# Rescheduling of the next batch's layer norm and of the normalised-input transposes within the beat pipeline

A Trainium2 kernel in raw Bass, reviewed for correctness before it was run.

## The reference

~~~python
import numpy as np
import jax
import jax.numpy as jnp
def _softmax(x, axis=-1):
    return jax.nn.softmax(x, axis=axis)
def _gelu(x):
    return jax.nn.gelu(x, approximate=True)
def _silu(x):
    return jax.nn.silu(x)
def _sigmoid(x):
    return jax.nn.sigmoid(x)
def _layernorm(x, axis=-1, eps=1e-05):
    m = jnp.mean(x, axis=axis, keepdims=True)
    v = jnp.var(x, axis=axis, keepdims=True)
    return (x - m) / jnp.sqrt(v + eps)
def _scatter_add(tgt, idx, src, axis=0):
    return tgt.at[idx].add(src)
def _segment_sum(src, seg, n):
    return jax.ops.segment_sum(src, seg, n)
kernel_name = 'mk_recurrent_d1_jaxref_r4_6f8e87'
def setup_inputs(seed: int=0):
    np.random.seed(seed)
    _w = jnp.asarray
    def _L0_attn_setup():
        import jax, jax.numpy as jnp
        import numpy as np
        B, N, H = (1, 1024, 512)
        NH, HD = (16, H // 16)
        WINDOW = 1024
        EPS = 1e-06
        THETA = 10000.0
        NEG = -1e+30
        def rmsnorm(x, w):
            var = jnp.mean(jnp.square(x.astype(jnp.float32)), axis=-1, keepdims=True)
            return (x * jax.lax.rsqrt(var + EPS)).astype(w.dtype) * w
        def rotate_half(x):
            x1, x2 = (x[..., :x.shape[-1] // 2], x[..., x.shape[-1] // 2:])
            return jnp.concatenate((-x2, x1), axis=-1)
        key = jax.random.key(seed)
        k1, k2, k3 = jax.random.split(key, 3)
        x = jax.random.normal(k1, (B, N, H), dtype=jnp.float32)
        w_qkv = jax.random.normal(k2, (H, 3 * H), dtype=jnp.float32) * (1.0 / np.sqrt(H))
        w_out = jax.random.normal(k3, (H, H), dtype=jnp.float32) * (1.0 / np.sqrt(H))
        q_gamma = jnp.ones((HD,), dtype=jnp.float32)
        k_gamma = jnp.ones((HD,), dtype=jnp.float32)
        return {'x': x, 'w_qkv': w_qkv, 'w_out': w_out, 'q_gamma': q_gamma, 'k_gamma': k_gamma}
    _L0_attn_in = _L0_attn_setup()
    def _L0_ffn_setup():
        import jax, jax.numpy as jnp
        import numpy as np
        DIM = 512
        HID = 1408
        ZERO_POINT = 128.0
        def _qlinear(x, wq, scale):
            W = (wq.astype(jnp.float32) - ZERO_POINT) * scale[:, None]
            return jnp.einsum('bsd,hd->bsh', x, W)
        key = jax.random.key(seed)
        ks = jax.random.split(key, 7)
        B, S = (4, 512)
        sg = jax.random.uniform(ks[1], (HID,)) * (0.02 / np.sqrt(DIM)) + 0.0001
        su = jax.random.uniform(ks[3], (HID,)) * (0.02 / np.sqrt(DIM)) + 0.0001
        sd = jax.random.uniform(ks[5], (DIM,)) * (0.02 / np.sqrt(HID)) + 0.0001
        return {'x': jax.random.normal(ks[0], (B, S, DIM), dtype=jnp.float32), 'wq_gate': jax.random.randint(ks[2], (HID, DIM), 0, 64, dtype=jnp.int32), 's_gate': sg, 'wq_up': jax.random.randint(ks[4], (HID, DIM), 0, 64, dtype=jnp.int32), 's_up': su, 'wq_down': jax.random.randint(ks[6], (DIM, HID), 0, 64, dtype=jnp.int32), 's_down': sd}
    _L0_ffn_in = _L0_ffn_setup()
    _d = {'L0_attn_x': _L0_attn_in['x'], 'L0_attn_w_qkv': _L0_attn_in['w_qkv'], 'L0_attn_w_out': _L0_attn_in['w_out'], 'L0_attn_q_gamma': _L0_attn_in['q_gamma'], 'L0_attn_k_gamma': _L0_attn_in['k_gamma'], 'L0_ffn_wq_gate': _L0_ffn_in['wq_gate'], 'L0_ffn_s_gate': _L0_ffn_in['s_gate'], 'L0_ffn_wq_up': _L0_ffn_in['wq_up'], 'L0_ffn_s_up': _L0_ffn_in['s_up'], 'L0_ffn_wq_down': _L0_ffn_in['wq_down'], 'L0_ffn_s_down': _L0_ffn_in['s_down']}
    _x0 = _d['L0_attn_x']
    _d['L0_attn_x'] = jax.random.normal(jax.random.fold_in(jax.random.key(seed), 1), (4, 512, 512), dtype=_x0.dtype)
    del _x0
    return _d
def reference(L0_attn_x, L0_attn_w_qkv, L0_attn_w_out, L0_attn_q_gamma, L0_attn_k_gamma, L0_ffn_wq_gate, L0_ffn_s_gate, L0_ffn_wq_up, L0_ffn_s_up, L0_ffn_wq_down, L0_ffn_s_down):
    def _L0_attn_ref(x, w_qkv, w_out, q_gamma, k_gamma):
        import jax, jax.numpy as jnp
        import numpy as np
        B, N, H = (1, 1024, 512)
        NH, HD = (16, H // 16)
        WINDOW = 1024
        EPS = 1e-06
        THETA = 10000.0
        NEG = -1e+30
        def rmsnorm(x, w):
            var = jnp.mean(jnp.square(x.astype(jnp.float32)), axis=-1, keepdims=True)
            return (x * jax.lax.rsqrt(var + EPS)).astype(w.dtype) * w
        def rotate_half(x):
            x1, x2 = (x[..., :x.shape[-1] // 2], x[..., x.shape[-1] // 2:])
            return jnp.concatenate((-x2, x1), axis=-1)
        b, n, _ = x.shape
        qkv = jnp.einsum('bnh,hm->bnm', x, w_qkv)
        q, k, v = jnp.split(qkv, 3, axis=-1)
        q = q.reshape(b, n, NH, HD).transpose(0, 2, 1, 3)
        k = k.reshape(b, n, NH, HD).transpose(0, 2, 1, 3)
        v = v.reshape(b, n, NH, HD).transpose(0, 2, 1, 3)
        q = rmsnorm(q, q_gamma)
        k = rmsnorm(k, k_gamma)
        inv_freq = 1.0 / THETA ** (jnp.arange(0, HD, 2, dtype=jnp.float32) / HD)
        t = jnp.arange(n, dtype=jnp.float32)
        freqs = t[:, None] * inv_freq[None, :]
        emb = jnp.concatenate((freqs, freqs), axis=-1)
        cos = jnp.cos(emb)[None, None, :, :]
        sin = jnp.sin(emb)[None, None, :, :]
        q = q * cos + rotate_half(q) * sin
        k = k * cos + rotate_half(k) * sin
        kv_len = k.shape[-2]
        q_idx = jnp.arange(n)[:, None] + (kv_len - n)
        k_idx = jnp.arange(kv_len)[None, :]
        mask = (q_idx >= k_idx) & (q_idx - k_idx <= WINDOW)
        scores = jnp.einsum('bhqd,bhkd->bhqk', q, k) / np.sqrt(HD)
        scores = jnp.where(mask[None, None, :, :], scores, NEG)
        attn = jax.nn.softmax(scores, axis=-1)
        out = jnp.einsum('bhqk,bhkd->bhqd', attn, v)
        out = out.transpose(0, 2, 1, 3).reshape(b, n, H)
        return jnp.einsum('bnh,hm->bnm', out, w_out)
    def _L0_ffn_ref(x, wq_gate, s_gate, wq_up, s_up, wq_down, s_down):
        import jax, jax.numpy as jnp
        import numpy as np
        DIM = 512
        HID = 1408
        ZERO_POINT = 128.0
        def _qlinear(x, wq, scale):
            W = (wq.astype(jnp.float32) - ZERO_POINT) * scale[:, None]
            return jnp.einsum('bsd,hd->bsh', x, W)
        gate = _qlinear(x, wq_gate, s_gate)
        gate = jax.nn.silu(gate)
        up = _qlinear(x, wq_up, s_up)
        return _qlinear(gate * up, wq_down, s_down)
    x = L0_attn_x
    xn = _layernorm(x, axis=-1)
    s = _L0_attn_ref(xn, L0_attn_w_qkv, L0_attn_w_out, L0_attn_q_gamma, L0_attn_k_gamma)
    g = _silu(_L0_ffn_ref(xn, L0_ffn_wq_gate, L0_ffn_s_gate, L0_ffn_wq_up, L0_ffn_s_up, L0_ffn_wq_down, L0_ffn_s_down))
    x = x + s * g
    return x
_drawn_inputs = setup_inputs
def setup_inputs(seed=0):
    import zlib
    import numpy as np
    out = dict(_drawn_inputs(seed))
    spreads = {'L0_attn_q_gamma': (1.0, 0.6), 'L0_attn_k_gamma': (1.0, 0.6)}
    factors = {'L0_attn_w_qkv': 8.0,
     'L0_attn_w_out': 8.0,
     'L0_ffn_s_gate': 8.0,
     'L0_ffn_s_up': 8.0,
     'L0_ffn_s_down': 8.0}
    for name, (base, spread) in spreads.items():
        noise = np.random.default_rng([zlib.crc32(name.encode()), seed]).standard_normal(out[name].shape)
        drawn = base * np.exp(spread * noise) if base else spread * noise
        out[name] = jnp.asarray(drawn.astype(out[name].dtype))
    for name, factor in factors.items():
        out[name] = (out[name] * factor).astype(out[name].dtype)
    return out
~~~

## The kernel before

This version passed the check below.

Parts that the change does not touch are left out, as marked.

~~~python
from contextlib import ExitStack
import numpy as np
import concourse.bass as bass
from concourse import mybir
ALU = mybir.AluOpType
ACT = mybir.ActivationFunctionType
AX = mybir.AxisListType
F32 = mybir.dt.float32
F32R = mybir.dt.float32r
BF16 = mybir.dt.bfloat16
I32 = mybir.dt.int32
B, N, H = 4, 512, 512
NH = 16
HD = H // NH
P = 128
TB = N // P
KT = H // P
G = 4
HG = NH // G
GC = HG * HD
HID = 1408
MT = HID // P
LN_EPS, RMS_EPS, THETA, NEG, ZERO = 1e-5, 1e-6, 10000.0, -1e30, 128.0
SCALE = 1.0 / float(np.sqrt(HD))
VW = 2 * HD + 1
KS = 3 * HD
VR = 4
ST_OPS = [[(0, 0, 512)], [(1, 0, 384), (3, 384, 128)], [(2, 0, 256)]]
TURN = ()
SM_OPS = [[(0, 1, 2, 3)], [(0, 1), (2, 3)], [(0,), (1,), (2,), (3,)], [(0,), (1,), TURN, (2,), (3,)]]
SM_BASE = [sum(len(o) for o in SM_OPS[:t]) for t in range(TB)]
SM_UNIT = sum(len(o) for o in SM_OPS)
NOP = len(ST_OPS)
ST_W = [sum(o[2] for o in ops) for ops in ST_OPS]
ST_AT = [sum(ST_W[:e]) for e in range(NOP)]
UO = HG * NOP
# ... lines 37 to 45 left out
def build(nc, x, w_qkv, w_out, q_gamma, k_gamma, w_gate, s_gate, w_up, s_up, w_down, s_down,
          cos_tab, sin_tab, ident, ident_b, mask_s, mask_t, s_dram, rd_dram, xnt_dram, out):
    top = ExitStack()
    with top:
        def sem(name):
            return top.enter_context(nc.semaphore(name))
        def tiles(stack):
            def sb(name, shape, dt=F32):
                return stack.enter_context(nc.sbuf_tensor(name, shape, dt))
            return sb
        psum = [top.enter_context(nc.psum_tensor(f"bank{n}", [P, 512], F32)) for n in range(8)]
        QKV_PS, X_PS, W_PS, ST_PS, PV_PS = psum[0:2], psum[2:4], psum[4], psum[5:7], psum[7]
        GU_PS, DN_PS = psum[0:4], psum[4:8]
        pa = ExitStack()
        sb = tiles(pa)
        wq_h = sb("wq_h", [P, KT, G * 3 * GC], F32R)
        wq_l = sb("wq_l", [P, KT, G * 3 * GC], F32R)
        wo_h = sb("wo_h", [P, KT, H], F32R)
        wo_l = sb("wo_l", [P, KT, H], F32R)
        xnt_h = sb("xnt_h", [P, KT, N], F32R)
        xnt_l = sb("xnt_l", [P, KT, N], F32R)
        xr = sb("xr", [P, TB, H])
        with ExitStack() as early:
            stage = tiles(early)("stage", [P, KT, G * 3 * GC + H])
        on_h = sb("on_h", [P, G, N], F32R)
        on_l = sb("on_l", [P, G, N], F32R)
        oh = sb("oh", [P, N])
        ol = sb("ol", [P, N])
        rdb = sb("rdb", [P, N])
        on = sb("on", [P, N])
        oraw = sb("oraw", [VW, HG, N])
        s_sb = sb("s_sb", [P, 2, H])
        den16 = sb("den16", [P, HG * TB])
        rd16 = sb("rd16", [P, HG * TB])
        idf = sb("idf", [P, P])
        idr = sb("idr", [P, P], F32R)
        idb = sb("idb", [P, P], BF16)
        msk_s = sb("msk_s", [P, P], BF16)
        msk_t = sb("msk_t", [P, P], BF16)
        gam = sb("gam", [P, 2, HD])
        cg = sb("cg", [P, TB, 2, HD])
        sg = sb("sg", [P, TB, 2, HD])
        half = sb("half", [P, 8])
        st6 = sb("st6", [P, 2, 8])
        mv = sb("mv", [P, 2, 8])
        ve = sb("ve", [P, 2, 8])
        rstd = sb("rstd", [P, 2, 8])
        sq = sb("sq", [P, 2, 2 * HG, HD + 1])
        ss = sb("ss", [P, 2, 8])
        rr = sb("rr", [P, 2, 8])
        qn = sb("qn", [P, 2, 2, HG, HD])
        ra = sb("ra", [P, 1, 2, HG, HD])
        rb = sb("rb", [P, 1, 2, HG, HD])
        ctab, stab = rb[:, 0, 0], rb[:, 0, 1]
        qp = sb("qp", [P, 2, 2 * GC])
        tt = sb("tt", [P, 2, HG, 6, HD], F32R)
        qst = sb("qst", [P, 2, HG, N], F32R)
        kst = sb("kst", [P, 2, HG, N], F32R)
        va = sb("va", [P, VR, TB, HG, VW], F32R)
        mx = sb("mx", [P, HG * TB])
        mrow0 = sb("mrow0", [TB, P], F32R)
        mrow = sb("mrow", [(HG - 1) * TB, P], F32R)
        pf = sb("pf", [P, sum(ST_W)])
        ph = sb("ph", [P, sum(ST_W)], F32R)
        pl = sb("pl", [P, sum(ST_W)], F32R)
        pa.close()
        pbs = ExitStack()
        sb = tiles(pbs)
        wgu = sb("wgu", [P, MT, KT, 2 * P], F32R)
        scales = sb("scales", [P, 2 * KT * G * 3 * GC - MT * KT * 2 * P])
        sgu = scales[:, 0:2 * MT].rearrange("p (a m) -> p a m", a=2)
        sdb = scales[:, 2 * MT:2 * MT + H]
        yt = sb("yt", [P, 2, H])
        gt = sb("gt", [P, 2, H])
        res = sb("res", [P, 2, H])
        spare = sb("spare", [P, 2, H])
        held = sb("held", [P, 2 * KT * N + TB * H])
        xs = sb("xs", [P, TB, 2, H])
        held2 = sb("held2", [P, 4 * N + HG * N + 2 * H + 2 * HG * TB])
        wd = sb("wd", [P, MT, H], F32R)
        ht_h = sb("ht_h", [P, MT, N], F32R)
        ht_l = sb("ht_l", [P, MT, N], F32R)
        gs = sb("gs", [P, 2, N])
        hf = sb("hf", [P, 2, N])
        pbs.close()
        id_in, c_in = sem("id_in"), sem("c_in")
        w_in = [sem(f"w_in{g}") for g in range(G + 1)]
        w_hi, w_lo = sem("w_hi"), sem("w_lo")
        idr_ok, ones_ok, tab_c, tab_ok = sem("idr_ok"), sem("ones_ok"), sem("tab_c"), sem("tab_ok")
        x_in = [sem(f"x_in{t}") for t in range(TB)]
        ln_s, ln_a, ln_v, ln_r = sem("ln_s"), sem("ln_a"), sem("ln_v"), sem("ln_r")
        xn_ok, xt_full, xt_hi, xt_lo = sem("xn_ok"), sem("xt_full"), sem("xt_hi"), sem("xt_lo")
        xs_out = sem("xs_out")
        qkv_full, sq_ok, vh_ok, ss_ok, rr_ok = (sem(n) for n in ("qkv_full", "sq_ok", "vh_ok", "ss_ok", "rr_ok"))
        qn_ok, vl_ok, rope_ok, qp_ok = (sem(n) for n in ("qn_ok", "vl_ok", "rope_ok", "qp_ok"))
        th_ok, tl_ok, tq_full, tk_full = (sem(n) for n in ("th_ok", "tl_ok", "tq_full", "tk_full"))
        tq_ev, tk_ev = sem("tq_ev"), sem("tk_ev")
        sm_full, sm_ok, mt_full, mt_ok, m_in = (sem(n) for n in ("sm_full", "sm_ok", "mt_full", "mt_ok", "m_in"))
        m0_in = sem("m0_in")
        st_full, p_ok, pl_ok, pv_ok, o_ev = (sem(n) for n in ("st_full", "p_ok", "pl_ok", "pv_ok", "o_ev"))
        og_in, d_in, rd_ok, rd_out, rb_in = (sem(n) for n in ("og_in", "d_in", "rd_ok", "rd_out", "rb_in"))
        os_ok, on_ok, onh_ok, onl_ok = (sem(n) for n in ("os_ok", "on_ok", "onh_ok", "onl_ok"))
        wo_full, s_ev = sem("wo_full"), sem("s_ev")
        s_out = [sem("s_out0"), sem("s_out1")]
        ws_in = [sem("ws_in0"), sem("ws_in1")]
        wc_ok, wd_ok, c2_in, xb_in = sem("wc_ok"), sem("wd_ok"), sem("c2_in"), sem("xb_in")
        gu_full, gs_ok, hf_ok, hh_ok, hl_ok = (sem(n) for n in ("gu_full", "gs_ok", "hf_ok", "hh_ok", "hl_ok"))
        dn_full, y_ok, g_ok, sgx_ok, res_ok = (sem(n) for n in ("dn_full", "y_ok", "g_ok", "sgx_ok", "res_ok"))
        xs_in = [sem(f"xs_in{t}") for t in range(TB)]
        r_out = [sem("r_out0"), sem("r_out1")]
        block = top.enter_context(nc.Block())
        def run_beats(eng, beat):
            for c in range(-8, 12):
                beat(0, c)
            with eng.Fori(0, B - 2) as r:
                for c in range(12, 28):
                    beat(r, c)
            for c in range(-4, 17):
                beat(B - 1, c)
        LAST = B * G - 1
        O_HIGH, O_PROJ = 4, 5
        STORE_AT = (2, 4, 7, 10)
        EARLY = 7
        def there(index, count):
            return not isinstance(index, int) or 0 <= index < count
        SM_A, SM_B, SM_C = [(0,), (0,), (0,), (0, 1)], [(), (1,), (1,), (3,)], [(), (), (2, 3), (4,)]
        SM_T = [(), (), (), (2,)]
        NB = B * G * TB
        def at(c, first):
            d, t = divmod(c - first, 16)
            return (d, t) if t < TB else (0, None)
        def ln_at(r, c):
            if isinstance(r, int) and r == 0 and c < TB - 8:
                return 0, c + 8
            b, t = r + 1 + (c + 3) // 16, {13: 0, 14: 1, 0: 2, 1: 3}.get(c % 16)
            return (b, t) if there(b, B) else (b, None)
        def sm_count(r, c):
            return SM_UNIT * 4 * r + SM_UNIT * (c // 4) + SM_BASE[c % 4]
        def load_x(eng, b, t):
            eng.dma_start(xr[:, t, :], x[b, t * P:(t + 1) * P, :]
                          if isinstance(b, int) else
                          x[bass.ds(b, 1), t * P:(t + 1) * P, :].rearrange("o p d -> (o p) d")
                          ).then_inc(x_in[t], 16)
        @block.sync
        def _(sp):
            def load_w(g):
                sp.dma_start(stage[:, :, g * 3 * GC:(g + 1) * 3 * GC],
                             w_qkv[:, :, g * 3 * GC:(g + 1) * 3 * GC]).then_inc(w_in[g], 16)
            load_x(sp, 0, 0)
            load_w(0)
            sp.dma_start(idf[:], ident).then_inc(id_in, 16)
            load_x(sp, 0, 1)
            for dst, src in ((ctab, cos_tab), (stab, sin_tab), (gam[:, 0, :], q_gamma.to_broadcast([P, HD])),
                             (gam[:, 1, :], k_gamma.to_broadcast([P, HD])), (idb[:], ident_b),
                             (msk_s[:], mask_s), (msk_t[:], mask_t)):
                sp.dma_start(dst, src).then_inc(c_in, 16)
            load_x(sp, 0, 2)
            load_w(1)
            load_x(sp, 0, 3)
            for g in range(2, G):
                load_w(g)
            sp.dma_start(stage[:, :, G * 3 * GC:], w_out).then_inc(w_in[G], 16)
            def gather(i, h):
                wait(sp, o_ev, 4 * i + h + 1)
                wait(sp, os_ok, i)
                sp.dma_start(oh[HD * h:HD * h + HD, :], oraw[0:HD, h, :]).then_inc(og_in, 16)
                sp.dma_start(ol[HD * h:HD * h + HD, :], oraw[HD:2 * HD, h, :]).then_inc(og_in, 16)
            def den_out(i):
                wait(sp, rd_ok, i)
                sp.dma_start(den16[:], oraw[2 * HD:VW, :, :].rearrange("o h (a n) -> o (h a) n", n=HG * TB)
                             ).then_inc(d_in, 16)
            def den_in(i):
                wait(sp, rd_ok, i + 1)
                sp.dma_start(rd_dram[0:1, :].rearrange("o (p n) -> (o p) n", n=HG * TB),
                             rd16[:]).then_inc(rd_out, 16)
                wait(sp, rd_out, 16 * (i + 1))
                wait(sp, on_ok, i)
                sp.dma_start(rdb[:], rd_dram.rearrange("o (h n) -> (o h) n", h=HG).rearrange(
                    "h (o n) -> h o n", o=1).to_broadcast([HG, HD, N])).then_inc(rb_in, 16)
            def load_xb(b):
                for n, t in ((0, xnt_h), (1, xnt_l)):
                    src = xnt_dram[n, b] if isinstance(b, int) else \
                        xnt_dram[n, bass.ds(b, 1)].rearrange("o p k n -> (o p) k n")
                    sp.dma_start(t[:].bitcast(F32), src).then_inc(xb_in, 16)
            def load_gu(m):
                wait(sp, wc_ok, m - 1)
                sp.dma_start(xr[:, 2 * (m % 2):2 * (m % 2) + 2, :].bitcast(I32).rearrange("p a n -> p (a n)"),
                             w_gate[m].rearrange("p k n -> p (k n)")).then_inc(ws_in[m % 2], 16)
            def m0_out(r, c, par):
                wait(sp, sm_ok, sm_count(r, c) + 3)
                sp.dma_start(qst[KS:KS + 1, par, 0:1, :].bitcast(F32).rearrange(
                    "o h (t n) -> o (h t) n", t=TB), mrow0[:].bitcast(F32)).then_inc(m0_in, 16)
            def m_out(r, c, par):
                wait(sp, mt_ok, 4 * r + c // 4 + 1)
                sp.dma_start(qst[KS:KS + 1, par, 1:HG, :].bitcast(F32).rearrange(
                    "o h (t n) -> o (h t) n", t=TB), mrow[:].bitcast(F32)).then_inc(m_in, 16)
            def s_store(b, t):
                wait(sp, s_ev, 4 * b + t + 1)
                dst = s_dram[b, t * P:(t + 1) * P, :] if isinstance(b, int) else \
                    s_dram[bass.ds(b, 1), t * P:(t + 1) * P, :].rearrange("o p d -> (o p) d")
                sp.dma_start(dst, s_sb[:, t % 2, :]).then_inc(s_out[t % 2], 16)
            def beat(r, c):
                k, final = c % 4, isinstance(r, int) and r == B - 1
                if c % 16 == 12 and there(r + c // 16 + 2, B):
                    nb = r + c // 16 + 2
                    turned = sp.snap(4 * nb)
                    wait(sp, xt_full, turned)
                    for t in range(TB):
                        load_x(sp, nb, t)
                if final and c == 9:
                    wait(sp, qkv_full, NB)
                    sp.dma_start(sgu[:, 0, :], s_gate).then_inc(c2_in, 16)
                    sp.dma_start(sgu[:, 1, :], s_up).then_inc(c2_in, 16)
                    sp.dma_start(sdb[:], s_down.to_broadcast([P, H])).then_inc(c2_in, 16)
                if final and 0 <= c - 9 < EARLY:
                    load_gu(c - 9)
                if final and c == 12:
                    wait(sp, xs_out, 32 * B)
                    load_xb(0)
                if k == 3 and there(16 * r + c + 4, NB):
                    m0_out(r, c + 4, (c + 4) // 4 % 2)
                if k == 3 and there(16 * r + c - 1, NB):
                    gather(4 * r + (c - 1) // 4, (c - 1) % 4)
                if k == 3 and there(16 * r + c + 4, NB):
                    m_out(r, c + 4, (c + 4) // 4 % 2)
                d, t = at(c, 20)
                if t is not None and there(r + d, B):
                    s_store(r + d, t)
                if k != 3 and there(16 * r + c - 1, NB):
                    i, h = 4 * r + (c - 1) // 4, (c - 1) % 4
                    gather(i, h)
                    if h == HG - 1:
                        den_out(i)
                        den_in(i)
                d, t = at(c, 9)
                if t == TB - 1 and there(r + 1 + d, B):
                    nb = r + 1 + d
                    wait(sp, xt_hi, 4 * nb + 4)
                    wait(sp, xt_lo, 4 * nb + 4)
                    for n, t_ in ((0, xnt_h), (1, xnt_l)):
                        dst = xnt_dram[n, nb] if isinstance(nb, int) else \
                            xnt_dram[n, bass.ds(nb, 1)].rearrange("o p k n -> (o p) k n")
                        sp.dma_start(dst, t_[:].bitcast(F32)).then_inc(xs_out, 16)
            run_beats(sp, beat)
            for m in range(EARLY, MT):
                load_gu(m)
            for q in range(MT):
                n = MT + q
                if q in STORE_AT:
                    s_store(B - 1, STORE_AT.index(q))
                if q < 2:
                    sp.wait_ge(wc_ok, n - 1)
                else:
                    sp.wait_ge(wd_ok, q - 1)
                sp.dma_start(xr[:, 2 * (n % 2), :].bitcast(I32), w_down[q]).then_inc(ws_in[n % 2], 16)
# ... lines 301 to 327 left out
        def _(pool):
# ... lines 329 to 371 left out
            def beat(r, c):
# ... lines 373 to 377 left out
                b, t = ln_at(r, c)
                if t is not None:
                    rstd_block(b, t)
                if isinstance(r, int) and r == 0 and c == -8:
# ... lines 382 to 390 left out
            for q in range(MT):
                n = MT + q
                count = len(range(n % 2, MT, 2)) + q // 2 + 1
                pool.wait_ge(ws_in[n % 2], 16 * count)
                pool.tensor_scalar(wd[:, q, :], xr[:, 2 * (n % 2), :].bitcast(I32), -ZERO, None, ALU.add).then_inc(wd_ok, 1)
        @block.scalar
        def _(act):
# ... lines 398 to 462 left out
            def beat(r, c):
# ... lines 464 to 467 left out
                d_s, t_s = at(c, 20)
                s_on = t_s is not None and there(r + d_s, B)
                def q_out():
                    if turned:
# ... lines 472 to 475 left out
                def xn_out():
                    d, t = at(c, 9)
                    if t is not None and there(r + 1 + d, B):
                        xt_high(r + 1 + d, t)
                if turned:
# ... lines 481 to 486 left out
                if k == 0 and (c - 8) // 4 % 4 != G - 1 and there(4 * r + (c - 8) // 4, B * G):
                    o_high(4 * r + (c - 8) // 4, (c - 8) // 4 % 4)
                if not s_on:
                    q_out()
                if isinstance(r, int) and r == 0 and -6 <= c <= -3:
# ... lines 492 to 545 left out
        def _(dve):
# ... lines 547 to 555 left out
            def ln_stats(b, t):
# ... lines 557 to 563 left out
                wait(dve, ln_a, n + 1)
                dve.tensor_scalar(ve[:, s, 0:1], mv[:, s, 1:2], LN_EPS, None, ALU.add).then_inc(ln_v, 1)
            def ln_apply(b, t):
                n = 4 * b + t
# ... lines 568 to 607 left out
            def maxima(r, c, ops):
                qb, w = c % 4, (c % 4 + 1) * P
                for o in ops:
# ... lines 611 to 617 left out
                    if heads == TURN:
                        wait(dve, m0_in, 16 * (4 * r + c // 4))
                        dve.tensor_scalar(mrow0[:], bank[0:TB, 0:P], -1.0, None, ALU.mult).then_inc(sm_ok, 1)
                        continue
                    h0 = heads[0]
# ... lines 623 to 633 left out
            def gu_weights(m):
# ... lines 635 to 637 left out
                dve.tensor_scalar(wgu[:, m], xr[:, 2 * (m % 2):2 * (m % 2) + 2, :].bitcast(I32).rearrange(
                    "p a (k n) -> p (a k) n", n=2 * P), -ZERO, None, ALU.add).then_inc(wc_ok, 1)
            def beat(r, c):
                j, k = 16 * r + c, c % 4
# ... lines 642 to 650 left out
                d, t = at(c, 9)
                if t is not None and there(r + 1 + d, B):
                    xt_low(r + 1 + d, t)
                if attend:
# ... lines 655 to 676 left out
                b, t = ln_at(r, c)
                if t is not None:
                    ln_stats(b, t)
                if rms:
                    rope_sum(j + 6, (c + 6) % 2)
                if attend:
                    p_low(j, 2)
                if t is not None:
                    ln_apply(b, t)
                if isinstance(r, int) and r == 0 and c == -8:
# ... lines 687 to 736 left out
        def _(pe):
            pe.wait_ge(id_in, 16)
            def xn_turn(n_, b, t):
                n = 4 * b + t
                wait(pe, xn_ok, n + 1)
                wait(pe, xt_lo, n)
                wait(pe, tk_ev, n_ + 1)
                for k in range(KT):
                    op = pe.transpose(W_PS[:, k * P:(k + 1) * P], xr[:, t, k * P:(k + 1) * P], idf[:])
                op.then_inc(xt_full, 1)
            def project(r, c, half_):
                n, g, t, s = 16 * r + c, c // 4 % 4, c % 4, c % 2
                if half_ == 0:
                    if g == 0:
                        b = r + c // 16
                        wait(pe, xt_hi, 4 * b + t + 1)
                        wait(pe, xt_lo, 4 * b + t + 1)
                    if isinstance(n, int) and n < 16:
                        pe.wait_ge(w_lo, g + 1)
                    wait(pe, sq_ok, n - 1)
                    wait(pe, vh_ok, n - 1)
                    wait(pe, vl_ok, n - 1)
                cols = slice(g * 3 * GC, (g + 1) * 3 * GC)
                todo = [(x_, w_, k) for x_, w_ in ((xnt_h, wq_h), (xnt_l, wq_h), (xnt_h, wq_l)) for k in range(KT)]
                m = len(todo) // 2
                for a, (x_, w_, k) in list(enumerate(todo))[half_ * m:half_ * m + m]:
                    op = pe.matmul(QKV_PS[s][:, 0:3 * GC], x_[:, k, t * P:(t + 1) * P], w_[:, k, cols],
                                   start=(a == 0), stop=(a == len(todo) - 1))
                if half_:
                    op.then_inc(qkv_full, 1)
            def turn(r, c, a):
                n, s = 16 * r + c, c % 2
                wait(pe, tl_ok, n + 1)
                wait(pe, tq_ev if a else tk_ev, n + a)
                for h in range(HG):
                    op = pe.transpose(W_PS[0:KS, h * P:(h + 1) * P].bitcast(F32R),
                                      tt[:, s, h, 3 * a:3 * a + 3, :].rearrange("p c d -> p (c d)"), idr[:])
                op.then_inc((tq_full, tk_full)[a], 1)
            def scores_t(r, c, e):
                n, par, h = NOP * (16 * r + c) + e, c // 4 % 2, c % 4
                if h < 2 and e == 0:
                    wait(pe, m_in if h else m0_in, 16 * (4 * r + c // 4 + 1))
                wait(pe, p_ok, n - 1)
                bank = ST_PS[(NOP * c + e) % 2]
                for j, c0, w in ST_OPS[e]:
                    pe.matmul(bank[:, c0:c0 + w], kst[0:KS + 1, par, h, j * P:(j + 1) * P],
                              qst[0:KS + 1, par, h, j * P:N], start=True, stop=False)
                    op = pe.matmul(bank[:, c0:c0 + P], idb[:], msk_t[:], start=False, stop=True)
                op.then_inc(st_full, 1)
            def p_v(r, c, e):
                j_, v, h = 16 * r + c, c // 4 % VR, c % 4
                wait(pe, pl_ok, NOP * j_ + e + 1)
                if e == 0:
                    wait(pe, o_ev, j_)
                    if h == 0:
                        wait(pe, vl_ok, j_ + 4)
                for j, c0, w in ST_OPS[e]:
                    a = ST_AT[e] + c0
                    for part in (ph, pl):
                        op = pe.matmul(PV_PS[0:VW, j * P:N], va[:, v, j, h, :], part[:, a:a + w],
                                       start=(j == 0 and part is ph), stop=(j == 2 and part is pl))
                op.then_inc(pv_ok, 1)
            def maxima(r, c, ops):
                n, par, qb, w = 16 * r + c, c // 4 % 2, c % 4, (c % 4 + 1) * P
                for o in ops:
                    if o >= len(SM_OPS[qb]):
                        continue
                    if o == 0:
                        wait(pe, tq_ev, n + 1)
                        wait(pe, tk_ev, n + 1)
                    wait(pe, sm_ok, sm_count(r, c) + o - 1)
                    bank = X_PS[(sm_count(0, c) + o) % 2]
                    if SM_OPS[qb][o] == TURN:
                        wait(pe, sm_ok, sm_count(r, c) + 1)
                        pe.transpose(bank[0:TB, 0:P], mx[:, 0:TB], idf[:]).then_inc(sm_full, 1)
                        continue
                    for a, h in enumerate(SM_OPS[qb][o]):
                        pe.matmul(bank[:, a * w:(a + 1) * w], qst[0:KS, par, h, qb * P:(qb + 1) * P],
                                  kst[0:KS, par, h, 0:w], start=True, stop=False)
                        op = pe.matmul(bank[:, (a + 1) * w - P:(a + 1) * w], idb[:], msk_s[:], start=False, stop=True)
                    op.then_inc(sm_full, 1)
            def max_turn(r, c):
                wait(pe, sm_ok, sm_count(r, c + 1))
                wait(pe, tk_ev, min(16 * r + c + 2, NB) if isinstance(r, int) else 16 * r + c + 2)
                pe.transpose(W_PS[0:(HG - 1) * TB, 0:P], mx[:, TB:], idf[:]).then_inc(mt_full, 1)
            def out_proj(b, t, part):
                if t == 0 and part != 1:
                    wait(pe, onl_ok if part else onh_ok, 4 * b + 4)
                todo = [(o_, w_, g) for o_, w_ in ((on_h, wo_h), (on_h, wo_l), (on_l, wo_h)) for g in range(G)]
                m = len(todo) // 3
                for a, (o_, w_, g) in list(enumerate(todo))[part * m:part * m + m]:
                    op = pe.matmul(W_PS[:], o_[:, g, t * P:(t + 1) * P], w_[:, g, :],
                                   start=(a == 0), stop=(a == len(todo) - 1))
                if part == 2:
                    op.then_inc(wo_full, 1)
            def beat(r, c):
                j, k = 16 * r + c, c % 4
                if isinstance(r, int) and r == 0 and c == -6:
                    pe.wait_ge(idr_ok, 1)
                if isinstance(r, int) and r == 0 and c == -4:
                    pe.wait_ge(c_in, 16 * 7)
                    pe.wait_ge(ones_ok, 4)
                attend, mxs, proj = there(j, NB), there(j + 4, NB), there(j + 7, NB)
                turned, before = there(j + 5, NB), there(j - 1, NB)
                d_o, t_o = at(c, 20)
                d_x, t_x = at(c, 9)
                def turn_q():
                    if turned:
                        w_free()
                        if t_o is not None and there(r + d_o, B):
                            wait(pe, s_ev, 4 * (r + d_o) + t_o + 1)
                        if t_x is not None and there(r + 1 + d_x, B):
                            wait(pe, xt_lo, 4 * (r + 1 + d_x) + t_x + 1)
                        turn(r, c + 5, 0)
                def turn_k():
                    if turned:
                        turn(r, c + 5, 1)
                def w_bank(part):
                    if t_o is not None and there(r + d_o, B):
                        if part == 0:
                            w_free()
                            wait(pe, tk_ev, min(j + 5, NB) if isinstance(j, int) else j + 5)
                        out_proj(r + d_o, t_o, part)
                def w_free():
                    if k == 0 and attend:
                        wait(pe, mt_ok, 4 * r + c // 4 + 1)
                def banks(group):
                    if mxs:
                        maxima(r, c + 4, group[k])
                if attend:
                    scores_t(r, c, 0)
                if t_x is not None and there(r + 1 + d_x, B):
                    w_free()
                    xn_turn(j + 4, r + 1 + d_x, t_x)
                if attend:
                    scores_t(r, c, 1)
                banks(SM_A)
                w_bank(0)
                if before:
                    p_v(r, c - 1, 1)
                    p_v(r, c - 1, 2)
                banks(SM_T)
                if t_o is not None or t_x is not None:
                    banks(SM_B)
                w_bank(1)
                if t_o is not None:
                    if attend:
                        scores_t(r, c, 2)
                    w_bank(2)
                    if proj:
                        project(r, c + 7, 0)
                turn_q()
                if t_o is None and t_x is None:
                    banks(SM_B)
                if t_o is None:
                    if attend:
                        scores_t(r, c, 2)
                    if proj:
                        project(r, c + 7, 0)
                banks(SM_C)
                if t_o is None:
                    turn_k()
                if proj:
                    project(r, c + 7, 1)
                if t_o is not None:
                    turn_k()
                if k == 3 and mxs:
                    max_turn(r, c + 4)
                if attend:
                    p_v(r, c, 0)
            run_beats(pe, beat)
            def gate_up(b, m):
                n = MT * b + m
                wait_slot(pe, hf_ok, n, m)
                for a in range(2):
                    todo = [(x_, k) for x_ in (xnt_h, xnt_l) for k in range(KT)]
                    for j, (x_, k) in enumerate(todo):
                        op = pe.matmul(GU_PS[2 * (m % 2) + a][:], wgu[:, m, k, a * P:(a + 1) * P], x_[:, k, :],
                                       start=(j == 0), stop=(j == len(todo) - 1))
                op.then_inc(gu_full, 1)
            def down(b, t):
                n = 4 * b + t
                wait_slot(pe, y_ok, n, t, TB)
                for m in range(MT):
                    if t == 0:
                        wait(pe, hl_ok, MT * b + m + 1)
                    for h_ in (ht_h, ht_l):
                        op = pe.matmul(DN_PS[t][:], h_[:, m, t * P:(t + 1) * P], wd[:, m, :],
                                       start=(m == 0 and h_ is ht_h), stop=(m == MT - 1 and h_ is ht_l))
                op.then_inc(dn_full, 1)
            def batch(b):
                wait(pe, xb_in, 32 * (b + 1))
                for m in range(MT):
                    if isinstance(b, int):
                        wait(pe, wc_ok, m + 1)
                    gate_up(b, m)
                    if isinstance(b, int) and 0 <= m - O_PROJ < TB:
                        wait(pe, s_ev, 4 * (B - 1) + m - O_PROJ)
                        for part in range(3):
                            out_proj(B - 1, m - O_PROJ, part)
                if isinstance(b, int):
                    pe.wait_ge(s_ev, 4 * B)
                    pe.wait_ge(o_ev, NB)
                    pe.wait_ge(wd_ok, MT)
                for t in range(TB):
                    down(b, t)
            pe.wait_ge(sm_ok, SM_UNIT * B * G)
            pe.wait_ge(vl_ok, NB)
            batch(0)
            with pe.Fori(1, B) as b:
                batch(b)
def kernel(L0_attn_x, L0_attn_w_qkv, L0_attn_w_out, L0_attn_q_gamma, L0_attn_k_gamma,
           L0_ffn_wq_gate, L0_ffn_s_gate, L0_ffn_wq_up, L0_ffn_s_up, L0_ffn_wq_down, L0_ffn_s_down):
    import ml_dtypes
    import concourse.bacc as bacc
    from concourse.bass_utils import run_bass_kernel_spmd
    def ar(a):
        return np.asarray(a)
    inv = (1.0 / np.float32(THETA) ** (np.arange(0, HD, 2, dtype=np.float32) / np.float32(HD))).astype(np.float32)
    ang = np.arange(N, dtype=np.float32)[:, None] * inv[None, :]
    ang = np.concatenate([ang, ang], -1)
    sign = np.where(np.arange(HD) < HD // 2, -1.0, 1.0)
    root = np.sqrt(float(HD))
    cos_tab = (np.cos(ang.astype(np.float64)) * root).astype(np.float32)
    sin_tab = (np.sin(ang.astype(np.float64)) * sign * root).astype(np.float32)
    tri = np.arange(P)
    arrays = {
        "x": np.ascontiguousarray(ar(L0_attn_x)),
        "w_qkv": np.ascontiguousarray(ar(L0_attn_w_qkv).reshape(KT, P, 3, G, GC).transpose(1, 0, 3, 2, 4)
                                      .reshape(P, KT, G * 3 * GC)),
        "w_out": np.ascontiguousarray(ar(L0_attn_w_out).reshape(KT, P, H).transpose(1, 0, 2)),
        "q_gamma": ar(L0_attn_q_gamma).reshape(1, HD),
        "k_gamma": ar(L0_attn_k_gamma).reshape(1, HD),
        "w_gu": np.ascontiguousarray(np.stack([ar(w).reshape(MT, P, KT, P).transpose(0, 3, 2, 1)
                                               for w in (L0_ffn_wq_gate, L0_ffn_wq_up)], 3).reshape(MT, P, KT, 2 * P)),
        "s_gate": np.ascontiguousarray(ar(L0_ffn_s_gate).reshape(MT, P).T),
        "s_up": np.ascontiguousarray(ar(L0_ffn_s_up).reshape(MT, P).T),
        "w_down": np.ascontiguousarray(ar(L0_ffn_wq_down).T.reshape(MT, P, H)),
        "s_down": ar(L0_ffn_s_down).reshape(1, H),
        "cos_tab": np.ascontiguousarray(cos_tab.reshape(TB, P, HD).transpose(1, 0, 2)),
        "sin_tab": np.ascontiguousarray(sin_tab.reshape(TB, P, HD).transpose(1, 0, 2)),
        "ident": np.eye(P, dtype=np.float32),
        "ident_b": np.eye(P, dtype=np.float32).astype(ml_dtypes.bfloat16),
        "mask_s": np.where(tri[None, :] > tri[:, None], NEG, 0.0).astype(ml_dtypes.bfloat16),
        "mask_t": np.where(tri[:, None] > tri[None, :], NEG, 0.0).astype(ml_dtypes.bfloat16),
    }
    nc = bacc.Bacc("TRN2", target_bir_lowering=False, num_devices=1)
    d = {k: nc.dram_tensor(k, a.shape, mybir.dt.from_np(a.dtype), kind="ExternalInput").ap()
         for k, a in arrays.items()}
    s_dram = nc.dram_tensor("s_dram", (B, N, H), F32, kind="Internal").ap()
    rd_dram = nc.dram_tensor("rd_dram", (1, HG * N), F32, kind="Internal").ap()
    xnt_dram = nc.dram_tensor("xnt_dram", (2, B, P, KT, N), F32, kind="Internal").ap()
    out = nc.dram_tensor("out", (B, N, H), F32, kind="ExternalOutput").ap()
    build(nc, d["x"], d["w_qkv"], d["w_out"], d["q_gamma"], d["k_gamma"], d["w_gu"], d["s_gate"], None,
          d["s_up"], d["w_down"], d["s_down"], d["cos_tab"], d["sin_tab"], d["ident"], d["ident_b"],
          d["mask_s"], d["mask_t"], s_dram, rd_dram, xnt_dram, out)
# ... lines 993 to 995 left out
~~~

## The change

The layer norm of the next batch moves from beats 13, 14, 0 and 1 of the sixteen-beat cycle to beats 0, 4, 5 and 6, so that its Vector and Pool work falls in other beats, still ahead of the transposes at beats 9 to 12. On the Tensor engine, in beats with a negative number, the transpose of the normalised tile is issued after the second scores step and the first row-maximum matmuls instead of before them. This lets ready matmuls go first while the layer norm result is still being produced. The arithmetic and the semaphore counts are meant to stay as they were.

~~~diff
--- before.py
+++ after.py
@@ -176,9 +176,9 @@
             return (d, t) if t < TB else (0, None)
         def ln_at(r, c):
             if isinstance(r, int) and r == 0 and c < TB - 8:
                 return 0, c + 8
-            b, t = r + 1 + (c + 3) // 16, {13: 0, 14: 1, 0: 2, 1: 3}.get(c % 16)
+            b, t = r + 1 + c // 16, {0: 0, 4: 1, 5: 2, 6: 3}.get(c % 16)
             return (b, t) if there(b, B) else (b, None)
         def sm_count(r, c):
             return SM_UNIT * 4 * r + SM_UNIT * (c // 4) + SM_BASE[c % 4]
         def load_x(eng, b, t):
@@ -856,17 +856,19 @@
                         if part == 0:
                             w_free()
                             wait(pe, tk_ev, min(j + 5, NB) if isinstance(j, int) else j + 5)
                         out_proj(r + d_o, t_o, part)
+                    if part == 0 and c < 0 and t_x is not None and there(r + 1 + d_x, B):
+                        xn_turn(j + 4, r + 1 + d_x, t_x)
                 def w_free():
                     if k == 0 and attend:
                         wait(pe, mt_ok, 4 * r + c // 4 + 1)
                 def banks(group):
                     if mxs:
                         maxima(r, c + 4, group[k])
                 if attend:
                     scores_t(r, c, 0)
-                if t_x is not None and there(r + 1 + d_x, B):
+                if c >= 0 and t_x is not None and there(r + 1 + d_x, B):
                     w_free()
                     xn_turn(j + 4, r + 1 + d_x, t_x)
                 if attend:
                     scores_t(r, c, 1)
~~~

## The check

The check is the build for the chip, then a run in the instruction-level simulator with its race detector on. The run must end, and the outputs must be finite and agree with the reference within bounds. The ways it can end:

A. it passes
B. a data race: two accesses to the same memory (SBUF, PSUM or DRAM) that nothing orders, a PSUM bank conflict among them
C. a semaphore race: a wait that different increments can meet, or an increment or clear that is not ordered with a wait and can change what the wait sees
D. deadlock or hang: instructions wait on each other for ever, whether the build finds the cycle, the simulator stops, or the run times out
E. NaN or inf turns up in an output or on the way
F. wrong values: finite, but they differ from the reference by more than the check allows
G. a read of memory that was never written or still holds another tile's data, or an access out of bounds
H. the build refuses the kernel: no space, an operand or instruction that the hardware rules do not allow, or a check of the builder such as low-precision accumulation
I. the chip stops the program with an error

## The review, before the run

**Layer norm beats.** `ln_at` now gives `b = r + 1 + c // 16` with `{0: 0, 4: 1, 5: 2, 6: 3}`.
- Lead-in (`r = 0`): c = -8..-5 still handle batch 0. c = 0, 4, 5, 6 handle batch 1.
- Loop, c = 12..27: c = 16, 20, 21, 22 handle batch `r + 2`, so batches 2 and 3 for r = 0 and 1.
- Tail (`r = 3`): b is 4 or 5, so `there(b, B)` drops it.

Each of the 16 tiles appears once and in order, so the `n + 1` counts hold.

**`xr` reuse.** `load_x` for batch `nb` runs at c % 16 == 12 after `wait(sp, xt_full, turned)`. The first layer norm now comes four beats later (before: one). The last tile is normalised at beat 6 and transposed at beat 12, behind `wait(pe, xn_ok, n + 1)`. The new order has more slack after the load and still finishes in time. Safe.

**Deadlock through the layer norm.** The Vector and Pool beats use the same `ln_at`. The residues k = 0, 1, 2 all carried a layer norm before. Nothing visible makes the Tensor engine need `xn_ok` before beat 9. Low risk.

**Which beats have c < 0 and a tile to turn.** `at(c, 9)` gives t = 0..3 for c = -7..-4. `run_beats` calls negative c twice: `beat(0, c)` from -8, and `beat(B - 1, c)` from -4. The moved call therefore runs at (0, -7..-4) and also at (3, -4), which is j = 44 in full steady state.

**Lead-in.** At (0, -4) the first maxima now precede `xn_turn`. They wait for `tq_ev` and `tk_ev` at 1. `xn_turn` already needed `tk_ev` at 1, and the k turn waits on `tq_ev`, so no new cycle arises. `attend` is false, so `w_free` did nothing there. Safe.

**Beat (3, -4), bank `W_PS`.** This place deserves the least trust.
- At the end of beat 43, `max_turn` writes `W_PS[0:12, 0:128]` and raises `mt_full` to 12.
- Another engine, whose code is left out, copies those rows for `mrow` and raises `mt_ok` to 12.
- `xn_turn` in beat 44 overwrites `W_PS[:, 0:512]`.

Before the change, `w_free()` stood directly ahead of `xn_turn`. Here k = 0 and `attend` is true, so it waited for `mt_ok` ≥ 4·3 + (-1) + 1 = 12.

In the new path `w_free()` sits inside `if t_o is not None`. `at(-4, 20)` is divmod(-24, 16) = (-2, 8), so `t_o` is None and the wait is skipped. The remaining `w_free()` in `turn_q` comes after the overwrite.

Other Tensor-engine waits between `max_turn` and the new `xn_turn`, checked for implied order:
- `p_v(43, 0)`: `pl_ok` 130 and `o_ev` 43, which are beat 43 work.
- `scores_t(44, 0)`: `m0_in` 192 and `p_ok` 131. `m0_in` follows `mrow0`, which comes from an X bank, not from `mrow`.
- `scores_t(44, 1)`: `p_ok` 132, the exponentials through beat 43.
- `maxima`: `tq_ev` 49, `tk_ev` 49, `sm_ok` 143. `max_turn` itself already waited for `tk_ev` 49 and `sm_ok` 144.
- `xn_turn`: `xn_ok` 16, `xt_lo` 15, `tk_ev` 49, all from before that copy.

None implies `mt_ok` 12. `m_in`, which would, is first awaited in beat 45. The read of `W_PS` and the transposes into it are unordered, and they share the bank and partitions 0 to 11. The Trainium skill's PSUM page says the hardware does not arbitrate such a collision.

In simulated time the copy may well finish first, since two scores steps and a maxima step lie between. Values might then be right, but a detector that follows semaphore order should still report it. A closing order could only hide in the omitted Scalar or Vector lines, and none of the awaited counts fits one.

**Loop beat c = 12.** It takes the `c >= 0` branch and keeps `w_free()`. Safe.

**Numerics, shapes, space.** Unchanged.

Chances: A 0.12, B 0.79, C 0.01, D 0.03, E 0.01, F 0.02, G 0.01, H 0.005, I 0.005.

Forecast: B

## The result

The version failed with a data race.

~~~text
PsumBankConflict: PSUM bank conflict (core 0): PE WRITE(bank4) and the earlier Activation READ(bank4) both use PSUM bank 4, partitions 0-31, and nothing orders them: the earlier instruction is Activation instruction #652 and engine PE is only synchronized with Activation instructions through #651. Two engines may not access one 2048-byte PSUM bank within the same 32-partition quadrant at the same time, reads included and whether or not their bytes overlap (here partitions 0-11 on Activation and 0-127 on PE): the bank is one single-ported RAM per partition and the hardware does not arbitrate. On trn2 the NEFF runs to completion and NRT reports TRAINIUM_NC_ERROR_TYPE_PSUM_COLLISION (NRT_EXEC_COMPLETED_WITH_ERR, code 1004), a colliding read can return corrupted data and a colliding Activation or DVE write is mostly dropped; measured for every pairing of a PE write, an Activation read or write and a DVE read or write in one block, clean across quadrants and across banks. Order the two with a semaphore wait, or put them on different banks. (neuron-cc's scheduler fences such pairs, in a pass concourse does not run; Tile serializes the accesses to each PSUM bank.)
Prior Instruction I-2645 : ACT Activation wait:S[m_in]>=R[Activation_tmp_2642] out=[dt.float32r@mrow_set:[[128, 12], [1, 128]]] in=[dt.float32@bank4_set:[[512, 12], [1, 128]], 0, -1, 0] func=ActivationFunctionType.Copy  update:S[mt_ok]++1
Current Instruction I-8013 :  PE Matmult wait:S[tk_ev]>=49 out=[dt.float32@bank4_set:[[512, 128], [1, 128]]] in=[dt.float32@idf_set:[[128, 128], [1, 128]], dt.float32@xr_set+1536:[[2048, 128], [1, 128]]] start_tensor_calc=True stop_tensor_calc=True is_transpose=True tile_size=(128, 128) tile_position=(0, 0) 
~~~

## The repair

A later version passed the same check. Against the failing version:

~~~diff
--- before.py
+++ after.py
@@ -834,46 +834,47 @@
                 if isinstance(r, int) and r == 0 and c == -6:
                     pe.wait_ge(idr_ok, 1)
                 if isinstance(r, int) and r == 0 and c == -4:
                     pe.wait_ge(c_in, 16 * 7)
                     pe.wait_ge(ones_ok, 4)
                 attend, mxs, proj = there(j, NB), there(j + 4, NB), there(j + 7, NB)
                 turned, before = there(j + 5, NB), there(j - 1, NB)
                 d_o, t_o = at(c, 20)
                 d_x, t_x = at(c, 9)
+                early = isinstance(r, int) and r == 0 and c < 0
                 def turn_q():
                     if turned:
                         w_free()
                         if t_o is not None and there(r + d_o, B):
                             wait(pe, s_ev, 4 * (r + d_o) + t_o + 1)
                         if t_x is not None and there(r + 1 + d_x, B):
                             wait(pe, xt_lo, 4 * (r + 1 + d_x) + t_x + 1)
                         turn(r, c + 5, 0)
                 def turn_k():
                     if turned:
                         turn(r, c + 5, 1)
                 def w_bank(part):
                     if t_o is not None and there(r + d_o, B):
                         if part == 0:
                             w_free()
                             wait(pe, tk_ev, min(j + 5, NB) if isinstance(j, int) else j + 5)
                         out_proj(r + d_o, t_o, part)
-                    if part == 0 and c < 0 and t_x is not None and there(r + 1 + d_x, B):
+                    if part == 0 and early and t_x is not None and there(r + 1 + d_x, B):
                         xn_turn(j + 4, r + 1 + d_x, t_x)
                 def w_free():
                     if k == 0 and attend:
                         wait(pe, mt_ok, 4 * r + c // 4 + 1)
                 def banks(group):
                     if mxs:
                         maxima(r, c + 4, group[k])
                 if attend:
                     scores_t(r, c, 0)
-                if c >= 0 and t_x is not None and there(r + 1 + d_x, B):
+                if not early and t_x is not None and there(r + 1 + d_x, B):
                     w_free()
                     xn_turn(j + 4, r + 1 + d_x, t_x)
                 if attend:
                     scores_t(r, c, 1)
                 banks(SM_A)
                 w_bank(0)
                 if before:
                     p_v(r, c - 1, 1)
                     p_v(r, c - 1, 2)
~~~

## Which parts matter

Each of these was run through the same check:

- only the part of the repair at lines 843 to 843 (from `def turn_q():`) of the failing version: failed with a data race, as before
- only the part of the repair at lines 860 to 860 (from `if part == 0 and c < 0 and t_x is not None and there(r + 1 + d_x, B):`) of the failing version: failed with a data race ("PsumBankConflict: PSUM bank conflict (core 0): Activation READ(bank4) and the earlier PE WRITE(bank4) both use PSUM bank 4, partitions 0-31, and nothing orders them: the earlier instruction is PE instruction #586 and engine Activation is only synchronized with PE instructions through #574. Two engines may not access one 2048-byte PSUM bank within the same 32-partition quadrant at the same time, reads included and whether or not their bytes overlap (here partitions 0-127 on PE and 0-127 on Activation): the bank is one single-ported RAM per partition and t")
- only the part of the repair at lines 870 to 870 (from `if c >= 0 and t_x is not None and there(r + 1 + d_x, B):`) of the failing version: deadlocked ("DeadlockException: Deadlock detected! / simulate(): machine quiescent with 7 timeline(s) still parked — deadlock: /   core 0 I-126: parked on SemWait { wait: SyncWait { sync_type: semaphore, id: 154, ant_name: Some("rd_ok"), wait_mode: sem_ge_imm, wait_value: Some(2), wait_reg: None }, receive_overhead_ns: 0 }")
- the repair without its part at lines 843 to 843 (from `def turn_q():`) of the failing version: failed with a data race, as before
- the repair without its part at lines 860 to 860 (from `if part == 0 and c < 0 and t_x is not None and there(r + 1 + d_x, B):`) of the failing version: failed with a data race ("PsumBankConflict: PSUM bank conflict (core 0): Activation READ(bank4) and the earlier PE WRITE(bank4) both use PSUM bank 4, partitions 0-31, and nothing orders them: the earlier instruction is PE instruction #2288 and engine Activation is only synchronized with PE instructions through #2272. Two engines may not access one 2048-byte PSUM bank within the same 32-partition quadrant at the same time, reads included and whether or not their bytes overlap (here partitions 0-127 on PE and 0-127 on Activation): the bank is one single-ported RAM per partition and")
- the repair without its part at lines 870 to 870 (from `if c >= 0 and t_x is not None and there(r + 1 + d_x, B):`) of the failing version: deadlocked ("DeadlockException: Deadlock detected! / simulate(): machine quiescent with 7 timeline(s) still parked — deadlock: /   core 0 I-1232: parked on SemWait { wait: SyncWait { sync_type: semaphore, id: 131, ant_name: Some("qn_ok"), wait_mode: sem_ge_imm, wait_value: Some(51), wait_reg: None }, receive_overhead_ns: 8 }")

## Why

**The fault.** The diff moves the transpose of the normalised tile to this place in `w_bank`, for every negative beat:

`if part == 0 and c < 0 and t_x is not None and there(r + 1 + d_x, B):`

The old place called `w_free()` first, and the new one does not. The `w_free()` inside `w_bank` stands under `if t_o is not None and there(r + d_o, B):`.

`run_beats` uses negative beats twice: `beat(0, c)` from -8 and `beat(B - 1, c)` from -4. At (0, -7..-4) `attend` is false, so `w_free()` never waited there and nothing is lost. At (3, -4) the pipeline is in steady state: j = 44, k = 0, `attend` true. `at(-4, 9)` gives tile 3, and `at(-4, 20)` gives None, so the wait for `mt_ok` is skipped.

**How the message arises.**
1. Beat 43 is c = 27 of the second loop trip, r = 1. Near its end, just before `p_v(r, c, 0)`, `max_turn` writes `W_PS[0:(HG - 1) * TB, 0:P]`: bank 4, partitions 0-11.
2. Activation copies those 12 rows to `mrow` and raises `mt_ok`. This is the prior instruction, I-2645.
3. In beat 44, `xn_turn(j + 4, ...)` gets `n_` = 48 and waits for `tk_ev` 49. It then transposes tile 3 (`xr_set+1536` is 3 × 512) into all 128 partitions of the same bank. I-8013 is the first of its four transposes.
4. Without `mt_ok` ≥ 4·3 − 1 + 1 = 12, the Tensor engine is synchronised only through Activation #651. The copy is #652.

**The repair.** `early` is true only for `r == 0 and c < 0`. Beat (3, -4) therefore goes back to the first place, behind `w_free()`, while the lead-in keeps the later place. This restores a real semaphore wait before the write, so it is a cure. The `ln_at` half of the change stays in the passing version and is not part of the fault.

**The parts.** All three lines are needed, since no part passes alone or can be left out.
- Line 843 alone only defines `early`, which nothing then uses. The race stays.
- Without 843, the name `early` appears to fall back to `with ExitStack() as early:` in `build`, a truthy object. That is a reading of the code, and it fits the runs, which do not stop on an undefined name. With 860 and 870 applied, every transpose would then move past `w_free()`, and the run reports a race as before.
- 860 alone would make tiles at c ≥ 0 be turned twice. At beat 9, the first such beat, the second call ends 4 + 4 + 4 = 12 Tensor instructions after the first (`scores_t` 1, maxima, transposes). The message gives #586 against #574.
- 870 alone would drop every transpose at c ≥ 0. In beat 9 `xn_turn` stood ahead of `turn_q`, which waits for `xt_lo` 5 (tile 0 of batch 1), and of `project`, which waits for `xt_hi` 5. With no transpose nothing supplies them, and the run deadlocks.
- 843 with 870 turns tile 3 twice at (3, -4). The distance is 4 + 8 + 4 = 16, and the message gives #2288 against #2272. The first conflict is gone from this report, and the second call now overwrites data that Activation reads.
- 843 with 860 gives (3, -4) no transpose at all. In that beat `turn_q` waits for `xt_lo` 16, and after it `project` (n = 51) for `xt_hi` 16, both after the place where the transpose stood, and the run deadlocks.

**Not settled.** No run shows whether the values would have been wrong. Putting `w_free()` directly before the moved `xn_turn` is another plausible cure, not run.

## On a chip

Yes, if the two accesses overlap: the Trainium skill's PSUM page says such a collision is not arbitrated, ends the run with status 1004 and can give the reader wrong data, here the row maxima bound for `mrow`. By the code, a transpose landing before the copy would also replace those maxima outright. No run shown measures how the timing falls on a chip.

## The review in hindsight

The forecast was right, and the review named the exact place. The deciding step was listing which beats satisfy `c < 0`: "`run_beats` calls negative c twice". That turned a line that reads like a lead-in special case into one that also runs at (3, -4). The second step was evaluating `at(-4, 20)`, which showed that the `w_free()` inside `w_bank` is skipped there.

The review then checked each remaining wait on the Tensor engine against `mt_ok` 12 and found none that implies it. The tool agrees: synchronised through #651, with the copy at #652. It also gave the right partitions, 0 to 11. The copying engine was left open because its code is left out, and the message names Activation. No real flaw shows in the steps that led to the forecast.

## What to carry to other kernels

When an instruction is moved within a schedule, list the waits that stood directly before it and check that each still precedes it on every path, including paths where a helper's wait sits under another condition. When the move is guarded by a beat number, enumerate every caller that produces that number: a negative beat here meant the lead-in in one call and steady state in another. Order PSUM accesses by bank and quadrant, since a 12-row read on one engine and a 128-row write on another, with nothing to order them, conflict when they share a bank and a quadrant, here partitions 0-31.
